# Five attention layers and two feed-forward layers over 1024 tokens

A Trainium2 kernel in raw Bass, and a series of changes to it. Each change is traced through the code, then its result is given.

The kernel runs the layers `sa`, `ca`, `f`, `l1`, `l2`, `g` and `l3` on 16 sequences of 64 tokens, split into `G = 4` groups of 256 tokens. At build time `timetable()` produces one list, `ORDER`, and each engine's program walks that list and issues the steps that belong to it. Each group owns one PSUM tensor `bank[g]`, and all groups share the four-bank tensor `score`. Semaphores order the engines: `nth` turns a step's position in `ORDER` into the count to await, while `own_before` and `turn_before` name the readers that must finish before `bank[g]` or `score` is written again. The sync engine issues all loads first, then one store per group.

## The inputs

The reference program's inputs, by name, type and shape:

~~~text
x: float32 [16, 64, 128]
ctx_1024: float32 [16, 64, 128]
itok_BxS_0_255: int32 [16, 64]
mask_BxS2_bf1: bool [16, 64]
L0_xattn_sa_in_w: float32 [384, 128]
L0_xattn_sa_in_b: float32 [384]
L0_xattn_sa_out_w: float32 [128, 128]
L0_xattn_sa_out_b: float32 [128]
L0_xattn_ca_q_w: float32 [128, 128]
L0_xattn_ca_q_b: float32 [128]
L0_xattn_ca_k_w: float32 [128, 128]
L0_xattn_ca_k_b: float32 [128]
L0_xattn_ca_v_w: float32 [128, 128]
L0_xattn_ca_v_b: float32 [128]
L0_xattn_ca_o_w: float32 [128, 128]
L0_xattn_ca_o_b: float32 [128]
L0_xattn_ffn_w1: float32 [512, 128]
L0_xattn_ffn_b1: float32 [512]
L0_xattn_ffn_w2: float32 [128, 512]
L0_xattn_ffn_b2: float32 [128]
L0_xattn_ln1_g: float32 [128]
L0_xattn_ln1_b: float32 [128]
L0_xattn_ln2_g: float32 [128]
L0_xattn_ln2_b: float32 [128]
L0_xattn_ln3_g: float32 [128]
L0_xattn_ln3_b: float32 [128]
L1_xattn_W_state: float32 [128, 128]
L1_xattn_b_state: float32 [128]
L1_xattn_W_token: float32 [128, 128]
L1_xattn_b_token: float32 [128]
L1_xattn_W_out: float32 [128, 128]
L1_xattn_b_out: float32 [128]
L1_xattn_W_upd: float32 [256, 128]
L1_xattn_b_upd: float32 [128]
L1_xattn_ln_gamma: float32 [128]
L1_xattn_ln_beta: float32 [128]
L2_xattn_Wq: float32 [128, 128]
L2_xattn_bq: float32 [128]
L2_xattn_Wk: float32 [128, 128]
L2_xattn_bk: float32 [128]
L2_xattn_Wv: float32 [128, 128]
L2_xattn_bv: float32 [128]
L2_xattn_W1: float32 [512, 128]
L2_xattn_b1: float32 [512]
L2_xattn_W2: float32 [128, 512]
L2_xattn_b2: float32 [128]
L2_xattn_ln_g: float32 [128]
L2_xattn_ln_b: float32 [128]
L3_xattn_gamma_q: float32 [128]
L3_xattn_gamma_kv: float32 [128]
L3_xattn_Wq: float32 [128, 128]
L3_xattn_Wk: float32 [128, 128]
L3_xattn_Wv: float32 [128, 128]
L3_xattn_Wo: float32 [128, 128]
~~~

## The kernel

This version passes the check below. Parts that the changes do not touch are left out, as marked.

~~~python
import concourse.bass as bass
from concourse import mybir
from contextlib import ExitStack
B, T, D, H, DH = 16, 64, 128, 16, 8
TOK = B * T
G = 4
GB = B // G
GT = GB * T
NJ = GT // 128
R = 4
HH = H // R
STRIDE = 4
K16 = T // STRIDE
F_CHUNKS = 4
EPS = 1e-5
EPS_RMS = 1.1920929e-07
EPS_DEN = 1e-6
SCALE = DH ** -0.5
BIG = 1e30
KEY_BIG = 3e38
MATS = ["sa_k", "sa_q", "ident", "center", "sa_v",
        "ca_q", "ca_k", "ca_v", "l1_q", "l1_k", "l1_v", "sa_o", "ca_o", "l1_updT", "l1_updsT", "l1_outT",
        "l2_q", "l2_k", "l2_v", "l3_q", "l3_k", "l3_v", "l3_o",
        "f_w1_0", "f_w1_1", "f_w1_2", "f_w1_3", "f_w2_0", "f_w2_1", "f_w2_2", "f_w2_3",
        "g_w1_0", "g_w1_1", "g_w1_2", "g_w1_3", "g_w2_0", "g_w2_1", "g_w2_2", "g_w2_3"]
SA_MATS, FIRST_MATS, NEXT_MATS = 2, 5, 23
COLS = ["sa_qb", "sa_kb", "ca_qb", "ca_kb", "l1_qb", "l1_kb", "l2_qb", "l2_kb",
        "sa_vb", "sa_ob", "ca_vb", "ca_ob", "f_b2", "l1_tb", "l1_ob", "l1_ub", "l2_vb", "g_b2",
        "sa_lg", "sa_lb", "ca_lg", "ca_lb", "f_lg", "f_lb", "l1_lg", "l1_lb", "l2_lg", "l2_lb",
        "l3_gq", "l3_gk", "f_b1_0", "f_b1_1", "f_b1_2", "f_b1_3", "g_b1_0", "g_b1_1", "g_b1_2", "g_b1_3"]
SMALL = {"head": (0, 4), "sel": (4, 4), "key": (8, 4), "half_head": (12, 32), "half_head_key": (44, 32), "pos": (76, 2)}
SMALL_N = 78
PATTERNS = ["halves", "later", "earlier"]
ATT = ["sa", "ca", "l1", "l2", "l3"]
MASKS = {"l1": 1, "l2": 2, "l3": 2}
P_UNITS = {"sa": NJ, "ca": 1, "l1": NJ, "l2": NJ, "l3": NJ}
P_SLOTS = 3
KEYS = {"sa": 0, "l1": 1, "l2": 2, "l3": 0}
VALUES = {"sa": 0, "ca": 1, "l1": 2, "l2": 0, "l3": 2}
V_BEFORE = {"l2": "sa", "l3": "l1"}
HEADS = {"sa": 0, "l1": 1, "l2": 0}
N_KEYS, N_HEADS, N_VALUES = 3, 2, 3
WC_OF = {"sa": 0, "ca": 1, "l1_upd": 2, "l1_res": 3, "f": 4, "l1": 8}
ROW_OF = {"sa": 0, "ca": 1, "f": 2, "l1": 3, "l2": 4}
W_BANK = {0: 3, 1: 2, 2: 3, 3: 3, 4: 3}
X_OF = {"x0": 0, "x1": 1, "x2": 0, "x3": 1, "x4": 0, "x5": 1, "x6": 0}
X_FROM = {"x1": "sa", "x2": "ca", "x3": "f", "x4": "l1", "x5": "l2"}
X_IN = {"sa": "x0", "ca": "x1", "f": "x2", "l1": "x3", "l2": "x4", "g": "x5", "l3": "x6"}
X_OUT = {"sa": "x1", "ca": "x2", "f": "x3", "l1": "x4", "l2": "x5"}
OWN = {"q": ["q_kept"], "m": ["m_row"], "av": ["divide"], "flip": ["attT"], "z": ["scale"], "flip_x": ["ln"],
       "h": ["gelu"], "y": ["x6"], "ms": ["floor"], "out": ["fin"], "k": ["k_kept"], "v": ["v_even", "v_odd"],
       "weights": ["weights_kept"], "ctx_rows": ["ctx_normed"]}
def turn_readers(k):
    step, name, g, i = k
    if step == "s":
        return [("max", name, g, 0)]
    return [("exp", name, g, x) for x in range(P_UNITS[name])]
def own_readers(k):
    step, name, g, i = k
    if step == "k" and name == "ca":
        return [("k_heads", name, g, 0)]
    return [(r,) + k[1:] for r in OWN[step]] if step != "av" else [("divide", name, g, 0)]
def timetable():
    jobs, tail = {}, {}
    def add(engine, cost, step, name="", g=0, i=0, after=()):
        after = [k + (0,) * (4 - len(k)) for k in after]
        jobs[step, name, g, i] = (engine, cost * SLOW if engine == "pe" else cost, after)
        return (step, name, g, i)
    groups = range(G)
    for n, (name, t) in enumerate((("x", 3.3), ("w0", 3.7), ("cols", 4.2), ("small", 4.7), ("w1", 5.5), ("x_rest", 7.),
                                   ("patterns", 7.5), ("ctx", 9.5), ("w2", 13), ("w3", 17), ("rest", 20))):
        add(f"load{n}", t, "load", name)
    def load(name):
        return ("load", name, 0, 0)
    w = [None] * 5
# ... lines 76 to 78 left out
        x = add("pe", cost, "weights", "", W_BANK[i], i, after=after + before)
        w[i] = add("dve", kept, "weights_kept", "", W_BANK[i], i, after=[x])
    ones = add("pool", 2.5, "ones", after=[load("w1")])
    consts = add("pool", 1.5, "sel", after=[load("small")])
    patterns = add("pool", 1.5, "patterns", after=[load("patterns")])
    v_base = {}
    for name in ("sa", "ca", "l1"):
        v_base[name] = [add("pool", 3.2 if name != "ca" else .6, "v_base", name, after=[load("small")])]
    v_base["l2"] = v_base["l3"] = []
    km = add("dve", .7, "key_mask", after=[load("rest")])
    bands = [add("dve", 2.8, "band", i=i, after=[load("rest"), load("small")]) for i in range(2)]
    add("dve", .7, "gammas", after=[load("w3")])
    cms = add("act", 2.4, "ctx_ms", after=[load("rest")])
    crs = add("pool", 1.9, "ctx_rs", after=[cms])
    ctx_scaled = add("dve", 1.2, "ctx_scale", after=[crs])
    for g in groups:
        k = add("pe", .35, "ctx_rows", "", g, after=[ctx_scaled])
        add("act", .3, "ctx_normed", "", g, after=[k])
    for name in ATT:
        for g in groups:
            x = [load("x_rest" if g else "x")]
            after = x if name == "sa" else [load("w2"), load("ctx")]
            k_free, v_free = [], []
            if name == "sa":
                k_free, v_free = [load("w0")], [load("w1")]
            if name == "l3":
                after = [("ctx_normed", "", g), ("gammas", "")]
                k_free, v_free = [("t", "sa", g)], [("av", "l1", g, NJ - 1)]
            if name == "l2":
                k_free, v_free = [("s", "sa", g)], [("av", "sa", g, NJ - 1)]
            k = add("pe", .6, "k", name, g, after=after + k_free)
            if name != "ca":
                k = add("act", .42, "k_kept", name, g, after=[k, load("cols")])
            if name != "l3":
                add("dve", .45 if name == "ca" else 1.25, "k_heads", name, g, after=[k, load("small"), load("cols")])
            v = add("pe", .5, "v", name, g, after=after + v_free)
            add("dve", 1.2 if name == "ca" else .6, "v_even", name, g, after=[v] + v_base[name])
            if name != "ca":
                add("act", .6, "v_odd", name, g, after=[v] + v_base[name])
    for g in groups:
        k = load("x_rest" if g else "x")
        def attention(name, k):
            k = add("pe", .6, "q", name, g, after=[k, load("w2" if name != "sa" else "w0")])
            kept = [add("act", .42, "q_kept", name, g, after=[k, load("cols")])]
            heads = [add("dve", 1.25, "q_heads", name, g, after=kept + [load("small")])] if name != "ca" else []
            stacked = kept + [("k_heads", name, g, 0)] if name != "l3" else heads + [("k_kept", name, g, 0)]
            if name == "l1":
                stacked += [km, ones]
            if name == "l2":
                stacked.append(patterns)
            if name == "l3":
                stacked += bands + [patterns]
                sq = add("act", .35, "x_sq", name, g, after=[("x6", "g", g)])
                ms = add("pe", .2, "ms", name, g, after=[sq] + kept)
                floored = [add("dve", .2, "floor", name, g, after=[ms])]
            else:
                floored = []
                s = add("pe", {"ca": .5, "l2": 1.8, "l1": 1.5}.get(name, 1.2), "s", name, g, after=stacked)
                k = add("dve", .7 if name == "ca" else 2.25, "max", name, g, after=[s])
                k = add("dve", .4, "max_parts", name, g, after=[k, ones])
                k = add("pe", .3, "m", name, g, after=[k, ones])
                stacked = [add("act", .4, "m_row", name, g, after=[k]), consts] + heads
                if name != "ca":
                    stacked.append(("k_kept", name, g, 0))
            t = add("pe", {"ca": .5, "l1": 1.9, "l2": 2.1}.get(name, 1.7), "t", name, g, after=stacked)
            k = floored
            for i in range(P_UNITS[name]):
                p = add("act", .65 if name == "ca" else 1.05, "exp", name, g, i, after=[t])
                if name == "l3":
                    p = add("dve", 1.2, "square", name, g, i, after=[p])
                k = [add("pe", .75, "av", name, g, i, after=[p, ("v_even", name, g)] + k
                         + ([("v_odd", name, g)] if name != "ca" else []))]
            k = add("dve", .8, "divide", name, g, after=k)
            k = add("pe", .35, "flip", name, g, after=[k])
            return add("act", .4, "attT", name, g, after=[k])
        def norm(name, k):
            k = add("pe", 2.2 if name == "f" else .95, "z", name, g,
                    after=[k, ("weights_kept", "", W_BANK[4], 4)] + ([("weights_kept", "", W_BANK[1], 1)] if name == "f" else []))
            k = add("act", .62, "var", name, g, after=[k])
            k = add("pool", 1., "rstd", name, g, after=[k])
            k = add("dve", .42, "scale", name, g, after=[k])
            k = add("pe", .35, "flip_x", name, g, after=[k])
            return add("act", .45, "ln", name, g, after=[k])
        def hidden(name, k):
            for i in range(2):
                h = add("pe", .9, "h", name, g, i, after=[k])
                k = add("act", .95, "gelu", name, g, i, after=[h] + (bands + [cms] if name == "f" else []))
            return k
# ... lines 167 to 182 left out
    def way(k):
        if k not in tail:
            tail[k] = jobs[k][1] + HOP + max([way(u) for u in users.get(k, [])], default=0)
        return tail[k]
    end, free, order, turns, ts, table, own = {}, {}, [], [], [], "exp", {}
    waiting = set(jobs)
    ready = {k for k in waiting if not jobs[k][2]}
    while waiting:
        best = None
# ... lines 192 to 222 left out
        ready.remove(k)
        ready |= {u for u in users.get(k, []) if u in waiting and all(x in end for x in jobs[u][2])}
        if k[0] in ("s", "t"):
            turns.append(k)
        if k[0] == "t":
            ts.append(k)
        if k[0] in OWN:
            own[k[2]] = k
    return order
HOP, DMA_HOP = 0.2, 2.0
LEAD = 5.3
TABLE_LOAD = 1.5
WORTH = 0.0054
SLOW = 1.03
AHEAD = {"out": -159, "flip_x f": 18, "v l3": -57, "q_heads sa": -30, "v l2": -45, "band": -186, "exp l3": 84,
         "ln ca": -54, "av l2": 18, "av l1": -21, "m_row l1": -153, "x_sq l3": -63, "gelu g": 105, "v_even l3": -243,
         "square l3": -201, "flip_x l1": 393, "k l2": -21, "z l2": -15, "divide l3": -237, "s l1": -21, "exp l1": 165,
         "q_heads l2": -105, "z ca": 27, "divide l1": 333, "exp sa": -72, "k_heads l1": -36, "flip sa": 21,
         "scale sa": -48, "v_even sa": -6, "s ca": -6, "ln l2": 36, "av sa": -9, "max_parts l1": 105, "t l3": -30,
         "attT l2": 159, "av l3": -30, "flip l2": -21, "ones": -21, "k_heads sa": 114, "floor l3": -90, "gammas": -21,
         "h g": -6, "attT sa": -24, "ln l1": -45, "flip_x l2": 15, "x6 g": -60, "scale f": 126, "k_kept l3": -90,
         "v_even l1": 6, "k_kept sa": 63, "m_row l2": -21, "q ca": 6, "m l1": -6}
ORDER = timetable()
SEEN, NTH = {}, {}
for k_ in ORDER:
    SEEN[k_[0]] = NTH[k_] = SEEN.get(k_[0], 0) + 1
TURN = [k_ for k_ in ORDER if k_[0] in ("s", "t")]
T_ORDER = [k_ for k_ in ORDER if k_[0] == "t"]
def nth(step, name="", g=0, i=0):
    return NTH[step, name, g, i]
def nth_all(step, name=""):
    return max(n for k, n in NTH.items() if k[:2] == (step, name))
def nth_of_layer(step, name, g, i=0):
    return sum(k[:2] == (step, name) and n <= NTH[step, name, g, i] for k, n in NTH.items())
def own_before(step, name, g, i=0):
    mine = [k for k in ORDER if k[0] in OWN and k[2] == g and not (k[0] == "av" and k[3])]
    n = mine.index((step, name, g, i))
    return [(r[0], NTH[r]) for r in own_readers(mine[n - 1]) if r in NTH] if n else []
def turn_before(step, name, g):
    n = TURN.index((step, name, g, 0))
    return [(r[0], NTH[r]) for r in turn_readers(TURN[n - 1])] if n else []
def last_av(t):
    return ("av",) + t[1:3] + (P_UNITS[t[1]] - 1,)
def build(nc, a, out):
    F, BF = mybir.dt.float32, mybir.dt.bfloat16
    ALU, ACT, AX = mybir.AluOpType, mybir.ActivationFunctionType, mybir.AxisListType
    ctx = ExitStack()
    with ctx:
        def sb(name, shape, dt=F):
            return ctx.enter_context(nc.sbuf_tensor(f"{name}_sb", shape, dt))
        sems = {}
        def sem(name):
            if name not in sems:
                sems[name] = ctx.enter_context(nc.semaphore(name))
            return sems[name]
        W = sb("W", [128, len(MATS), 128])
        V = sb("V", [128, len(COLS)])
        def mat(n):
            return W[:, MATS.index(n), :]
        def col(n):
            return V[:, COLS.index(n):COLS.index(n) + 1]
        x_buf = [sb("xa", [128, TOK]), sb("xb", [128, TOK])]
# ... lines 285 to 310 left out
        WC = sb("WC", [128, 9, 128])
# ... lines 312 to 330 left out
        bank = [ctx.enter_context(nc.psum_tensor(f"bank{g}", [128, 512], F)) for g in range(G)]
        score = ctx.enter_context(nc.psum_tensor("score", [128, 4, 512], F))
        def const(n):
            a0, w = SMALL[n]
            return small[:, a0:a0 + w]
        def pattern(n):
            return patb[:, PATTERNS.index(n), :, :]
        def X(x):
            return x_buf[X_OF[x]]
        def tok(g):
            return slice(g * GT, (g + 1) * GT)
        def rows_of(r, n=32):
            return slice(32 * r, 32 * r + n)
        def of_batch(b):
            return slice(b * T, (b + 1) * T)
        block = ctx.enter_context(nc.Block())
        @block.sync
        def _(sp):
            sp.dma_start(x_buf[0][:, tok(0)], a["xT"][:, tok(0)]).then_inc(sem("x_first"), 16)
            sp.dma_start(W[:, 0:SA_MATS, :], a["mats"][:, 0:SA_MATS, :]).then_inc(sem("w0_loaded"), 16)
            sp.dma_start(V[:], a["cols"]).then_inc(sem("v_loaded"), 16)
            sp.dma_start(small[:], a["small"]).then_inc(sem("small_loaded"), 16)
            sp.dma_start(W[:, SA_MATS:FIRST_MATS, :], a["mats"][:, SA_MATS:FIRST_MATS, :]).then_inc(sem("w1_loaded"), 16)
            sp.dma_start(x_buf[0][:, GT:TOK], a["xT"][:, GT:TOK]).then_inc(sem("x_loaded"), 16)
            sp.dma_start(pat[:].rearrange("p a h n -> p (a h n)"), a["patterns"]).then_inc(sem("pat_loaded"), 16)
            sp.dma_start(ctxT[:], a["ctxT"]).then_inc(sem("ctx_loaded"), 16)
            sp.dma_start(W[:, FIRST_MATS:NEXT_MATS, :], a["mats"][:, FIRST_MATS:NEXT_MATS, :]
                         ).then_inc(sem("w2_loaded"), 16)
            sp.dma_start(W[:, NEXT_MATS:, :], a["mats"][:, NEXT_MATS:, :]).then_inc(sem("w3_loaded"), 16)
            sp.dma_start(cn[:], a["ctx"].rearrange("(n p) d -> p n d", p=128)).then_inc(sem("cn_loaded"), 16)
            sp.dma_start(km_u8[:], a["key_mask"].to_broadcast([128, TOK])).then_inc(sem("km_loaded"), 16)
            sp.dma_start(idx, a["idx"].to_broadcast([128, TOK])).then_inc(sem("idx_loaded"), 16)
            for step, name, g, i in ORDER:
                if step == "store":
                    sp.wait_ge(sem("fin"), nth("fin", "", g))
                    sp.dma_start(out[g * GT:(g + 1) * GT, :].rearrange("(j p) d -> p j d", p=128),
                                 fin[:, g, :].rearrange("p (j d) -> p j d", j=NJ)).then_inc(sem("stored"), 16)
            sp.wait_ge(sem("stored"), 16 * G)
        @block.tensor
        def _(pe):
            def take(step, name, g, i=0):
                for reader, n in own_before(step, name, g, i):
                    pe.wait_ge(sem(reader), n)
                return bank[g]
            def take_turn(step, name, g):
                for reader, n in turn_before(step, name, g):
                    pe.wait_ge(sem(reader), n)
            def mm(o, l, r, start=True, stop=True):
                return pe.matmul(o, l, r, start=start, stop=stop)
            def mm_onto(o, l, r, start):
                return pe.matmul(o, l, r, start=start, stop=True, skip_group_check=True)
            def x_ready(name, g):
                x = X_IN[name]
                if x == "x0":
                    pe.wait_ge(sem("x_loaded" if g else "x_first"), 16)
                elif x == "x6":
                    pe.wait_ge(sem("x6"), nth("x6", "g", g))
                else:
                    pe.wait_ge(sem("ln"), nth("ln", X_FROM[x], g))
            def weights(i):
                o = take("weights", "", W_BANK[i], i)
# ... lines 392 to 403 left out
                elif i == 2:
                    pe.wait_ge(sem("weights_kept"), nth("weights_kept", "", W_BANK[0], 0))
                    pe.wait_ge(sem("v_loaded"), 16)
                    last = mm(o[:, 0:128], mat("l1_outT"), WC[:, WC_OF["l1_upd"], :])
                elif i == 3:
                    pe.wait_ge(sem("weights_kept"), nth("weights_kept", "", W_BANK[2], 2))
                    for name, terms in (("sa", [("sa_vb", WC[:, 0, :]), ("sa_ob", mat("center"))]),
                                        ("ca", [("ca_vb", WC[:, 1, :]), ("ca_ob", mat("center"))]),
# ... lines 412 to 418 left out
                else:
                    pe.wait_ge(sem("weights_kept"), nth("weights_kept", "", W_BANK[3], 3))
                    pe.wait_ge(sem("ones_ready"), 1)
                    for c in range(5):
# ... lines 423 to 425 left out
            def source(name, g):
                if name == "sa":
                    pe.wait_ge(sem("x_loaded" if g else "x_first"), 16)
                    return x_buf[0]
                pe.wait_ge(sem("w2_loaded"), 16)
                if name == "l3":
                    pe.wait_ge(sem("ctx_normed"), nth("ctx_normed", g=g))
                    pe.wait_ge(sem("gammas"), 1)
                    return ctxN
                pe.wait_ge(sem("ctx_loaded"), 16)
                return ctxT
            def keys(name, g):
                o = take("k", name, g)
                if name == "sa":
                    pe.wait_ge(sem("w0_loaded"), 16)
                mm(o[:, 0:GT], mat(f"{name}_k"), source(name, g)[:, tok(g)]).then_inc(sem("k"), 1)
            def values(name, g):
                o = take("v", name, g)
                if name == "sa":
                    pe.wait_ge(sem("w1_loaded"), 16)
                src = source(name, g)
                for j in range(NJ):
                    t = g * GT + j * 128
                    last = mm(o[:, j * 128:(j + 1) * 128], src[:, t:t + 128], mat(f"{name}_v"))
                last.then_inc(sem("v"), 1)
# ... lines 451 to 482 left out
            def max_rows(name, g):
                o = take("m", name, g)[:, 0:GT // 2].bitcast(BF)
                pe.wait_ge(sem("max_parts"), nth("max_parts", name, g))
                pe.wait_ge(sem("ones_ready"), 1)
                for j in range(NJ):
                    last = pe.transpose(o[:, j * 128:(j + 1) * 128],
                                        m_part[:, g, j, :, :].rearrange("p r c -> p (r c)"), identb[:, :])
                last.then_inc(sem("m"), 1)
# ... lines 491 to 503 left out
                def place(x, r):
                    c = 64 * ((r + x) % 2)
                    return score[c:c + 64, 2 * x + r // 2, :].rearrange("p (j h q) -> p j h q", j=NJ, h=HH)
# ... lines 507 to 567 left out
            def flip(step, name, g, signal):
                o = take(step, name, g)
                pe.wait_ge(sem(signal), nth(signal, name, g))
                for j in range(NJ):
                    last = pe.transpose(o[:, j * 128:(j + 1) * 128], att[:, g, j, :], mat("ident"))
                last.then_inc(sem(step), 1)
# ... lines 574 to 600 left out
            def hidden(name, g, i):
                x_ready(name, g)
                o = take("h", name, g, i)
                for c in range(2):
                    last = mm(o[:, c * GT:(c + 1) * GT], mat(f"{name}_w1_{2 * i + c}"), X(X_IN[name])[:, tok(g)])
                last.then_inc(sem("h"), 1)
            for step, name, g, i in ORDER:
# ... lines 608 to 619 left out
                elif step == "q":
                    x_ready(name, g)
                    pe.wait_ge(sem("w0_loaded" if name == "sa" else "w2_loaded"), 16)
                    if name == "l3":
                        pe.wait_ge(sem("gammas"), 1)
                    o = take("q", name, g)
                    mm(o[:, 0:GT], mat(f"{name}_q"), X(X_IN[name])[:, tok(g)]).then_inc(sem("q"), 1)
                elif step == "s":
                    scores(name, g)
# ... lines 629 to 642 left out
                elif step == "y":
                    o = take("y", "g", g)
                    pe.wait_ge(sem("gelu"), nth("gelu", "g", g, 1))
                    for c in range(F_CHUNKS):
                        last = mm(o[:, 0:GT], mat(f"g_w2_{c}"), hid[:, c, tok(g)], start=c == 0,
                                  stop=c == F_CHUNKS - 1)
                    last.then_inc(sem("y"), 1)
                elif step == "ms":
                    o = take("ms", name, g)
                    pe.wait_ge(sem("x_sq"), nth("x_sq", name, g))
                    pe.wait_ge(sem("ones_ready"), 1)
                    for j in range(NJ):
                        last = mm(o[:, j:j + 1], x_sq[:, g, j * 128:(j + 1) * 128], ones_col[:, :])
                    last.then_inc(sem("ms"), 1)
                elif step == "out":
                    o = take("out", "", g)
                    pe.wait_ge(sem("attT"), nth("attT", "l3", g))
                    for j in range(NJ):
                        oj = o[:, j * 128:(j + 1) * 128]
                        mm(oj, X("x6")[:, g * GT + j * 128:g * GT + (j + 1) * 128], mat("ident"), stop=False)
                        last = mm(oj, attT[:, g, j * 128:(j + 1) * 128], mat("l3_o"), start=False)
                    last.then_inc(sem("out"), 1)
        @block.scalar
        def _(act):
            def value_half(name, g):
                act.wait_ge(sem("v"), nth("v", name, g))
                if name in V_BEFORE:
                    act.wait_ge(sem("av"), nth("av", V_BEFORE[name], g, NJ - 1))
                else:
                    act.wait_ge(sem("v_base"), nth("v_base", name))
                src = bank[g][64:128, 0:256].rearrange("p (c e n) -> p c e n", e=2, n=HH * DH)
                for f in range(2):
                    dst = v_ext[VALUES[name]][64 * f:64 * f + 64, 1, g * NJ:(g + 1) * NJ, :, :].rearrange(
                        "p j (a e h) n -> p (j a) e h n", e=2, h=HH)
                    last = act.activation(dst[:, :, 1 - f, :, 0:DH],
                                          src[:, :, 1 - f, :].rearrange("p c (h n) -> p c h n", n=DH), ACT.Copy)
                last.then_inc(sem("v_odd"), 1)
            def exps(name, g, i):
                u = T_ORDER.index(("t", name, g, 0))
                act.wait_ge(sem("t"), nth("t", name, g))
                if u >= P_SLOTS:
                    act.wait_ge(sem("av"), nth(*last_av(T_ORDER[u - P_SLOTS])))
                if name == "ca":
                    src = score[:, :, :].rearrange("p a (j n) -> p (a j) n", j=NJ)[:, :, 0:T]
# ... lines 687 to 689 left out
                    dst = probs[:, u % P_SLOTS, i * 4 * GT:(i + 1) * 4 * GT].rearrange("p (a n) -> p a n", a=4)
                if name == "l3":
                    act.activation(dst, src, ACT.Relu).then_inc(sem("exp"), 1)
                else:
                    act.activation(dst, src, ACT.Exp, scale=SCALE).then_inc(sem("exp"), 1)
            act.wait_ge(sem("v_loaded"), 16)
            for step, name, g, i in ORDER:
                if step == "q_kept":
                    act.wait_ge(sem("q"), nth("q", name, g))
                    if name == "l3":
                        last = act.activation(q_kept[:, g, :], bank[g][:, 0:GT], ACT.Copy)
                    else:
                        last = act.activation(q_kept[:, g, :], bank[g][:, 0:GT], ACT.Identity,
                                              bias=col(f"{name}_qb"), scale=1.0)
                    last.then_inc(sem("q_kept"), 1)
                elif step == "k_kept":
                    act.wait_ge(sem("k"), nth("k", name, g))
                    dst = k_kept[KEYS[name]][:, g, :]
                    if name == "l3":
                        act.wait_ge(sem("t"), nth("t", "sa", g))
                        last = act.activation(dst, bank[g][:, 0:GT], ACT.Copy)
                    else:
                        last = act.activation(dst, bank[g][:, 0:GT], ACT.Identity, bias=col(f"{name}_kb"), scale=1.0)
                    last.then_inc(sem("k_kept"), 1)
                elif step == "v_odd":
                    value_half(name, g)
                elif step == "ctx_ms":
                    act.wait_ge(sem("cn_loaded"), 16)
                    for n in range(B // 2):
                        last = act.activation(ctx_sq[:, n, :], cn[:, n, :], ACT.Square,
                                              scale=D ** -0.5, accum_out=cms[:, n:n + 1])
                    last.then_inc(sem("ctx_ms"), 1)
                elif step == "ctx_normed":
                    act.wait_ge(sem("ctx_rows"), nth("ctx_rows", g=g))
                    act.activation(ctxN[:, tok(g)], bank[g][:, 0:GT], ACT.Copy).then_inc(sem("ctx_normed"), 1)
                elif step == "m_row":
                    act.wait_ge(sem("m"), nth("m", name, g))
                    act.activation(m_row[:, g, :], bank[g][:, 0:GT // 2].bitcast(BF), ACT.Copy
                                   ).then_inc(sem("m_row"), 1)
                elif step == "exp":
                    exps(name, g, i)
                elif step == "attT":
                    act.wait_ge(sem("flip"), nth("flip", name, g))
                    act.activation(attT[:, g, :], bank[g][:, 0:GT], ACT.Copy).then_inc(sem("attT"), 1)
                elif step == "var":
                    act.wait_ge(sem("z"), nth("z", name, g))
                    for j in range(NJ):
                        last = act.activation(att[:, g, j, :], bank[g][:, j * 128:(j + 1) * 128], ACT.Square,
                                              scale=D ** -0.5, accum_out=var[:, g, j:j + 1])
                    last.then_inc(sem("var"), 1)
                elif step == "ln":
                    act.wait_ge(sem("flip_x"), nth("flip_x", name, g))
                    act.activation(X(X_OUT[name])[:, tok(g)], bank[g][:, 0:GT], ACT.Identity,
                                   bias=col(f"{name}_lb"), scale=col(f"{name}_lg")).then_inc(sem("ln"), 1)
                elif step == "gelu":
                    act.wait_ge(sem("h"), nth("h", name, g, i))
                    if name == "f" and i == 0:
                        act.wait_ge(sem("band"), 2)
                    for c in range(2):
                        cc = 2 * i + c
                        last = act.activation(hid[:, cc, tok(g)], bank[g][:, c * GT:(c + 1) * GT], ACT.Gelu,
                                              bias=col(f"{name}_b1_{cc}"), scale=1.0)
                    last.then_inc(sem("gelu"), 1)
                elif step == "x_sq":
                    act.wait_ge(sem("x6"), nth("x6", "g", g))
                    act.activation(x_sq[:, g, :], X("x6")[:, tok(g)], ACT.Square, scale=D ** -0.5
                                   ).then_inc(sem("x_sq"), 1)
                elif step == "fin":
                    act.wait_ge(sem("out"), nth("out", "", g))
                    act.activation(fin[:, g, :], bank[g][:, 0:GT], ACT.Copy).then_inc(sem("fin"), 1)
        @block.vector
        def _(dve):
            def weights_kept(i):
                dve.wait_ge(sem("weights"), nth("weights", "", W_BANK[i], i))
                o = bank[W_BANK[i]]
                if i < 2:
                    last = dve.tensor_copy(WC[:, 4 * i:4 * i + 4, :].rearrange("p a n -> p (a n)"), o[:, :])
                elif i == 2:
                    last = dve.tensor_copy(WC[:, 8, :], o[:, 0:128])
                elif i == 3:
                    dve.tensor_copy(row_part[:, 0, :], o[:, 0:5]).then_inc(sem("row_part"), 1)
                    dve.wait_ge(sem("row_part"), 1)
                    dve.tensor_tensor(row_rest[:], o[:, 0:5], row_part[:, 0, :], ALU.subtract).then_inc(sem("row_part"), 1)
                    dve.wait_ge(sem("row_part"), 2)
                    dve.tensor_copy(row_part[:, 1, :], row_rest[:]).then_inc(sem("row_part"), 1)
                    dve.wait_ge(sem("row_part"), 3)
                    last = dve.tensor_tensor(row_part[:, 2, :], row_rest[:], row_part[:, 1, :], ALU.subtract)
                else:
                    last = dve.tensor_copy(rows[:], o[0:3, 0:320].bitcast(BF))
                last.then_inc(sem("weights_kept"), 1)
            def keys_by_head(name, g):
                dve.wait_ge(sem("small_loaded"), 16)
                if name == "ca":
# ... lines 783 to 785 left out
                    dve.scalar_tensor_tensor(kc_kept[:, g, :].rearrange("p (x c) -> p x c", c=STRIDE), k, col("ca_kb"),
                                             const("head").unsqueeze(1).to_broadcast([128, GT // STRIDE, STRIDE]),
                                             ALU.add, ALU.mult).then_inc(sem("k_heads"), 1)
                    return
                if name == "l2":
                    dve.wait_ge(sem("s"), nth("s", "sa", g))
                dve.wait_ge(sem("k_kept"), nth("k_kept", name, g))
                dve.tensor_tensor(k_heads[HEADS[name]][:, g, :, :],
                                  k_kept[KEYS[name]][:, g, :].unsqueeze(1).to_broadcast([128, HH, GT]),
                                  const("head").unsqueeze(2).to_broadcast([128, HH, GT]), ALU.mult
                                  ).then_inc(sem("k_heads"), 1)
            def queries_by_head(name, g):
                dve.wait_ge(sem("q_kept"), nth("q_kept", name, g))
                dve.wait_ge(sem("small_loaded"), 16)
                last = dve.tensor_tensor(q_heads[:, g, :, :], q_kept[:, g, :].unsqueeze(1).to_broadcast([128, HH, GT]),
                                         const("head").unsqueeze(2).to_broadcast([128, HH, GT]), ALU.mult)
                last.then_inc(sem("q_heads"), 1)
            def value_half(name, g):
                dve.wait_ge(sem("v"), nth("v", name, g))
                if name in V_BEFORE:
                    dve.wait_ge(sem("av"), nth("av", V_BEFORE[name], g, NJ - 1))
                else:
                    dve.wait_ge(sem("v_base"), nth("v_base", name))
                for x in range(2) if name == "ca" else (0,):
                    src = bank[g][64 * x:64 * x + 64, 0:256].rearrange("p (c e n) -> p c e n", e=2, n=HH * DH)
                    for f in range(2):
                        e = (f + x) % 2
                        dst = v_ext[VALUES[name]][64 * f:64 * f + 64, x, g * NJ:(g + 1) * NJ, :, :].rearrange(
                            "p j (a e h) n -> p (j a) e h n", e=2, h=HH)[:, :, e, :, 0:DH]
                        v = src[:, :, e, :].rearrange("p c (h n) -> p c h n", n=DH)
                        if name == "ca":
                            last = dve.tensor_tensor(dst, v, const("key")[64 * x:64 * x + 64, :].unsqueeze(1).unsqueeze(3)
                                                     .to_broadcast([64, 2 * NJ, HH, DH]), ALU.mult)
                        else:
                            last = dve.tensor_copy(dst, v)
                last.then_inc(sem("v_even"), 1)
            def band_half(i):
                dve.wait_ge(sem("idx_loaded"), 16)
                dve.wait_ge(sem("small_loaded"), 16)
                pos = const("pos")[:, i:i + 1]
                n = 2 * (nth("band", i=i) - 1)
                if n:
                    dve.wait_ge(sem("band"), 1)
                dve.tensor_scalar(dist, idx, pos, None, ALU.subtract).then_inc(sem("distance"), 1)
                dve.wait_ge(sem("distance"), n + 1)
                dve.tensor_tensor(dist, dist, dist, ALU.mult).then_inc(sem("distance"), 1)
                dve.wait_ge(sem("distance"), n + 2)
                dve.tensor_scalar(band[:, i, :], dist, 1.0, -BIG, ALU.is_gt, ALU.mult).then_inc(sem("band"), 1)
            def maxima(name, g):
                dve.wait_ge(sem("s"), nth("s", name, g))
                o = m_col[:, g, :, :, :]
                if name == "ca":
                    src = score[:, :, :].rearrange("p r (j n) -> p (r j) n", j=NJ)[:, :, 0:T].rearrange(
                        "p c (k h) -> p c h k", h=HH)
                    o = o.rearrange("p r j h -> p (r j) h")
                else:
                    src = score[:, :, :].rearrange("p r (c k) -> p (r c) k", k=T)
                    o = o.rearrange("p r j h -> p (r j h)")
                dve.tensor_reduce(o, src, AX.X, ALU.max).then_inc(sem("max"), 1)
            def max_parts(name, g):
                dve.wait_ge(sem("max"), nth("max", name, g))
                dve.wait_ge(sem("ones_ready"), 1)
                src = m_col[:, g, :, :, :].rearrange("p r j h -> p j r h")
                dve.tensor_scalar(m_part[:, g, :, :, 0:HH], src, -1.0, None, ALU.mult).then_inc(sem("max_hi"), 1)
                dve.wait_ge(sem("max_hi"), nth("max_parts", name, g))
                dve.tensor_tensor(m_part[:, g, :, :, HH:2 * HH], src, m_part[:, g, :, :, 0:HH], ALU.add
                                  ).then_inc(sem("max_parts"), 1)
            def divide(name, g):
                src = bank[g][:, 0:NJ * 144].rearrange("p (h n) -> p h n", n=DH + 1)
                rd = rden[:, g, :, :].rearrange("p j h -> p (j h)")
                dve.wait_ge(sem("av"), nth("av", name, g, P_UNITS[name] - 1))
                den = src[:, :, DH]
                if name == "l3":
                    dve.wait_ge(sem("floor"), nth("floor", name, g))
                    dve.tensor_tensor(rden[:, g, :, :], den.rearrange("p (j h) -> p j h", j=NJ),
                                      floor[:, g, :].unsqueeze(2).to_broadcast([128, NJ, H]),
                                      ALU.max).then_inc(sem("den_floored"), 1)
                    dve.wait_ge(sem("den_floored"), nth_of_layer("divide", name, g))
                    den = rd
                dve.reciprocal(rd, den).then_inc(sem("rden"), 1)
                dve.wait_ge(sem("rden"), nth("divide", name, g))
                dve.tensor_tensor(att[:, g, :, :].rearrange("p j (h n) -> p (j h) n", n=DH), src[:, :, 0:DH],
                                  rd.unsqueeze(2).to_broadcast([128, NJ * H, DH]), ALU.mult
                                  ).then_inc(sem("divide"), 1)
            for step, name, g, i in ORDER:
                if step == "weights_kept":
# ... lines 872 to 918 left out
        def _(pool):
            pool.memset(half[:], -0.5).then_inc(sem("half_ready"), 1)
            for step, name, g, i in ORDER:
                if step == "ones":
                    pool.memset(ones[:], 1.0)
                    pool.memset(ones_row[:], 1.0)
                    pool.memset(ones_col[:], 1.0)
                    pool.memset(m_part[:], 0.0)
                    pool.wait_ge(sem("w1_loaded"), 16)
                    pool.tensor_copy(identb[:], mat("ident")).then_inc(sem("ones_ready"), 1)
                elif step == "sel":
                    pool.wait_ge(sem("small_loaded"), 16)
                    pool.tensor_copy(sel[:], const("sel").unsqueeze(2).to_broadcast([128, HH, 64])).then_inc(sem("sel"), 1)
                    pool.tensor_copy(sel_ca[:], const("sel").unsqueeze(1).to_broadcast([128, K16, HH])
                                     ).then_inc(sem("sel"), 1)
                elif step == "patterns":
                    pool.wait_ge(sem("pat_loaded"), 16)
                    pool.tensor_copy(patb[:].rearrange("p a h n -> p (a h n)"), pat[:].rearrange("p a h n -> p (a h n)")
                                     ).then_inc(sem("patterns"), 1)
                elif step == "v_base":
                    ve = v_ext[VALUES[name]]
                    pool.wait_ge(sem("small_loaded"), 16)
                    pool.memset(ve[:], 0.0).then_inc(sem("v_zero"), 1)
                    pool.wait_ge(sem("v_zero"), nth("v_base", name))
                    mask = const("half_head_key" if name == "ca" else "half_head").rearrange("p (x h) -> p x h", x=2)
                    pool.tensor_copy(ve[:, :, :, :, DH], mask.unsqueeze(2).to_broadcast([128, 2, G * NJ, H])
                                     ).then_inc(sem("v_base"), 1)
                elif step == "ctx_rs":
                    pool.wait_ge(sem("half_ready"), 1)
                    pool.wait_ge(sem("ctx_ms"), 1)
                    pool.tensor_scalar(cmse[:], cms[:], EPS_RMS, None, ALU.add).then_inc(sem("ctx_ms_eps"), 1)
                    pool.wait_ge(sem("ctx_ms_eps"), 1)
                    pool.tensor_tensor(crs[:], cmse[:], half[:], ALU.pow).then_inc(sem("ctx_rs"), 1)
                elif step == "rstd":
                    pool.wait_ge(sem("half_ready"), 1)
                    pool.wait_ge(sem("var"), nth("var", name, g))
                    pool.tensor_scalar(vare[:, g, :], var[:, g, :], EPS, None, ALU.add).then_inc(sem("var_eps"), 1)
                    pool.wait_ge(sem("var_eps"), nth("rstd", name, g))
                    pool.tensor_tensor(rstd[:, g, :], vare[:, g, :], half[:, 0:NJ], ALU.pow
                                       ).then_inc(sem("rstd"), 1)
# ... lines 959 to 980 left out
def kernel(**inp):
# ... lines 982 to 984 left out
    def arr(n):
        return np.asarray(inp[n])
# ... lines 987 to 1038 left out
    a = {n: nc.dram_tensor(f"in_{n}", x.shape, mybir.dt.from_np(x.dtype), kind="ExternalInput").ap()
         for n, x in arrays.items()}
    out = nc.dram_tensor("out", (TOK, D), mybir.dt.float32, kind="ExternalOutput").ap()
# ... lines 1042 to 1045 left out
~~~

## The check

Each version is built for the chip and then run in the instruction-level simulator with its race detector on. The run must end, and the outputs must be finite and agree with the reference within bounds. A version can fail by a data race (a PSUM bank conflict among them), a semaphore race, a deadlock, NaN or inf, wrong values, a read of memory that it has not written, or a refusal by the build. The simulator fills memory that was never written with NaN and refuses most reads of bytes that still belong to an earlier tile.

## Change 1, to the kernel above

~~~diff
--- before.py
+++ after.py
@@ -18,7 +18,7 @@
 SCALE = DH ** -0.5
 BIG = 1e30
 KEY_BIG = 3e38
-MATS = ["sa_k", "sa_q", "ident", "center", "sa_v",
+MATS = ["ident", "center", "sa_q", "sa_k", "sa_v",
         "ca_q", "ca_k", "ca_v", "l1_q", "l1_k", "l1_v", "sa_o", "ca_o", "l1_updT", "l1_updsT", "l1_outT",
         "l2_q", "l2_k", "l2_v", "l3_q", "l3_k", "l3_v", "l3_o",
         "f_w1_0", "f_w1_1", "f_w1_2", "f_w1_3", "f_w2_0", "f_w2_1", "f_w2_2", "f_w2_3",
~~~

The change reorders the first five names of `MATS`, so that `ident` and `center` occupy the first two slots of `W` and `sa_q` and `sa_k` the next two. Two things are to be checked: whether every reader of `ident` and `center` waits for the DMA that fills their slots, and whether the `w0_loaded` waits before the `sa` keys and queries cover the slots that `mat` returns.

`ident` and `center` are now slots 0 and 1, written by the DMA on `W[:, 0:SA_MATS, :]` under `w0_loaded`. Pool's copy of `mat("ident")` awaits only `w1_loaded`, a later DMA on the same queue. Both span 128 partitions and use all 16 engines, and the Trainium skill's page "DMA: Bandwidth & Descriptors" states that an increment lands after every earlier write from its engine, so this wait covers slot 0. `flip` follows its group's `sa` keys, which awaited `w0_loaded`.

`sa_k` is now slot 3, and `W[:, SA_MATS:FIRST_MATS, :]` writes slots 2 to 4 under `w1_loaded`. For group 0 `keys` awaits `w0_loaded` and, in `source`, `x_first`; then its matmul reads slot 3. The timetable lets `k` follow loads `x` and `w0`, while the `w1_loaded` wait stands in `values`, whose `v` follows load `w1`. The fifth DMA can still be writing slot 3 during that read, which is a data race.

The `sa` `q` step of group 0 reads slot 2 behind the same kind of waits, `w0_loaded` and the load of its `x`, so it is exposed in the same way until the tensor engine has passed a wait that covers the fifth DMA, such as the one on `w1_loaded` in `values`.

Verdict: it fails with a data race.

Result: the version failed with a data race.

~~~text
RaceCondition: Single-core race (core 0)
READ(W_sb) without proper synchronization with prior op WRITE(W_sb) that updates w1_loaded to 16, but this READ only waited on w1_loaded >= 0. The prior op is SDMA packets on HWDGE queue of SP (qSPDynamicHW) engines 0,1,2,3,4,5,6,7,8,9,10,11,12,13,14,15 (#4 on engine 0).
Prior Instruction I-56 :  SP DMACopy out=[dt.float32@W_sb_set+256:[[4992, 128], [1, 384]]] in=[dt.float32@in_mats_set+256:[[4992, 128], [1, 384]]] queue=qSPDynamicHW mode=Copy oob_is_err=True cce_op=AluOpType.bypass single_packet=False ant_dge_precooked=True  update:S[w1_loaded]+=16
[cut]
~~~

## Change 2, to the kernel above

~~~diff
--- before.py
+++ after.py
@@ -59,6 +59,8 @@
     step, name, g, i = k
     if step == "k" and name == "ca":
         return [("k_heads", name, g, 0)]
+    if step == "q" and name == "l3":
+        return [("q_heads", name, g, 0)]
     return [(r,) + k[1:] for r in OWN[step]] if step != "av" else [("divide", name, g, 0)]
 def timetable():
     jobs, tail = {}, {}
@@ -119,8 +121,8 @@
         k = load("x_rest" if g else "x")
         def attention(name, k):
             k = add("pe", .6, "q", name, g, after=[k, load("w2" if name != "sa" else "w0")])
-            kept = [add("act", .42, "q_kept", name, g, after=[k, load("cols")])]
-            heads = [add("dve", 1.25, "q_heads", name, g, after=kept + [load("small")])] if name != "ca" else []
+            kept = [add("act", .42, "q_kept", name, g, after=[k, load("cols")])] if name != "l3" else []
+            heads = [add("dve", 1.25, "q_heads", name, g, after=(kept or [k]) + [load("small")])] if name != "ca" else []
             stacked = kept + [("k_heads", name, g, 0)] if name != "l3" else heads + [("k_kept", name, g, 0)]
             if name == "l1":
                 stacked += [km, ones]
@@ -362,10 +364,11 @@
             sp.dma_start(idx, a["idx"].to_broadcast([128, TOK])).then_inc(sem("idx_loaded"), 16)
             for step, name, g, i in ORDER:
                 if step == "store":
-                    sp.wait_ge(sem("fin"), nth("fin", "", g))
-                    sp.dma_start(out[g * GT:(g + 1) * GT, :].rearrange("(j p) d -> p j d", p=128),
-                                 fin[:, g, :].rearrange("p (j d) -> p j d", j=NJ)).then_inc(sem("stored"), 16)
-            sp.wait_ge(sem("stored"), 16 * G)
+                    for j in range(NJ):
+                        t = g * GT + j * 128
+                        sp.wait_ge(sem("fin"), NJ * (nth("fin", "", g) - 1) + j + 1)
+                        sp.dma_start(out[t:t + 128, :], fin[:, g, j * 128:(j + 1) * 128]).then_inc(sem("stored"), 16)
+            sp.wait_ge(sem("stored"), 16 * G * NJ)
         @block.tensor
         def _(pe):
             def take(step, name, g, i=0):
@@ -660,8 +663,7 @@
                     for j in range(NJ):
                         oj = o[:, j * 128:(j + 1) * 128]
                         mm(oj, X("x6")[:, g * GT + j * 128:g * GT + (j + 1) * 128], mat("ident"), stop=False)
-                        last = mm(oj, attT[:, g, j * 128:(j + 1) * 128], mat("l3_o"), start=False)
-                    last.then_inc(sem("out"), 1)
+                        mm(oj, attT[:, g, j * 128:(j + 1) * 128], mat("l3_o"), start=False).then_inc(sem("out"), 1)
         @block.scalar
         def _(act):
             def value_half(name, g):
@@ -696,12 +698,8 @@
             for step, name, g, i in ORDER:
                 if step == "q_kept":
                     act.wait_ge(sem("q"), nth("q", name, g))
-                    if name == "l3":
-                        last = act.activation(q_kept[:, g, :], bank[g][:, 0:GT], ACT.Copy)
-                    else:
-                        last = act.activation(q_kept[:, g, :], bank[g][:, 0:GT], ACT.Identity,
-                                              bias=col(f"{name}_qb"), scale=1.0)
-                    last.then_inc(sem("q_kept"), 1)
+                    act.activation(q_kept[:, g, :], bank[g][:, 0:GT], ACT.Identity, bias=col(f"{name}_qb"), scale=1.0
+                                   ).then_inc(sem("q_kept"), 1)
                 elif step == "k_kept":
                     act.wait_ge(sem("k"), nth("k", name, g))
                     dst = k_kept[KEYS[name]][:, g, :]
@@ -755,8 +753,10 @@
                     act.activation(x_sq[:, g, :], X("x6")[:, tok(g)], ACT.Square, scale=D ** -0.5
                                    ).then_inc(sem("x_sq"), 1)
                 elif step == "fin":
-                    act.wait_ge(sem("out"), nth("out", "", g))
-                    act.activation(fin[:, g, :], bank[g][:, 0:GT], ACT.Copy).then_inc(sem("fin"), 1)
+                    for j in range(NJ):
+                        act.wait_ge(sem("out"), NJ * (nth("out", "", g) - 1) + j + 1)
+                        act.activation(fin[:, g, j * 128:(j + 1) * 128], bank[g][:, j * 128:(j + 1) * 128], ACT.Copy
+                                       ).then_inc(sem("fin"), 1)
         @block.vector
         def _(dve):
             def weights_kept(i):
@@ -795,9 +795,14 @@
                                   const("head").unsqueeze(2).to_broadcast([128, HH, GT]), ALU.mult
                                   ).then_inc(sem("k_heads"), 1)
             def queries_by_head(name, g):
-                dve.wait_ge(sem("q_kept"), nth("q_kept", name, g))
+                if name == "l3":
+                    dve.wait_ge(sem("q"), nth("q", name, g))
+                    src = bank[g][:, 0:GT]
+                else:
+                    dve.wait_ge(sem("q_kept"), nth("q_kept", name, g))
+                    src = q_kept[:, g, :]
                 dve.wait_ge(sem("small_loaded"), 16)
-                last = dve.tensor_tensor(q_heads[:, g, :, :], q_kept[:, g, :].unsqueeze(1).to_broadcast([128, HH, GT]),
+                last = dve.tensor_tensor(q_heads[:, g, :, :], src.unsqueeze(1).to_broadcast([128, HH, GT]),
                                          const("head").unsqueeze(2).to_broadcast([128, HH, GT]), ALU.mult)
                 last.then_inc(sem("q_heads"), 1)
             def value_half(name, g):
~~~

The change lets `queries_by_head` read the `l3` queries from PSUM, and splits `out`, `fin` and the store into one part per 128 tokens. Two things are to be checked: whether the next writer of `bank[g]` after the `l3` `q` step waits for `q_heads`, and whether the scalar engine's read of one half of `bank[g]` is kept apart from the tensor engine's writes to the other.

`own_readers` returns `[("q_heads", name, g, 0)]` for the `l3` `q`, `own_before` pairs it with its `NTH`, and `take` makes the next writer of `bank[g]` await that count. `queries_by_head` adds 1 to `q_heads` per job, on the instruction that reads PSUM. The first place holds.

`bank[g]` is `[128, 512]` fp32, 512 × 4 = 2048 bytes, which is one bank. The `out` step issues four matmuls into it on all partitions: two on columns 0:128, then two on 128:256, and the second and fourth add 1 to `out`. `fin` with j = 0 awaits `NJ * (nth("out", "", g) - 1) + j + 1`, which the second matmul satisfies, and reads columns 0:128.

The tensor engine has no wait before the third and fourth matmuls, so it can write 128:256 while the scalar engine reads. The Trainium skill's page "PSUM — Partial Sum Buffer" says that two engines on one bank and quadrant collide even on disjoint columns. No semaphore orders the two, so the first group to reach `out` already races.

Verdict: it fails with a data race.

Result: the version failed with a data race.

~~~text
PsumBankConflict: PSUM bank conflict (core 0): Activation READ(bank0) and the earlier PE WRITE(bank0) both use PSUM bank 0, partitions 0-31, and nothing orders them: the earlier instruction is PE instruction #2816 and engine Activation is only synchronized with PE instructions through #2814. Two engines may not access one 2048-byte PSUM bank within the same 32-partition quadrant at the same time, reads included and whether or not their bytes overlap (here partitions 0-127 on PE and 0-127 on Activation): the bank is one single-ported RAM per partition and the hardware does not arbitrate. On trn2 the NEFF runs to completion and NRT reports TRAINIUM_NC_ERROR_TYPE_PSUM_COLLISION (NRT_EXEC_COMPLETED_WITH_ERR, code 1004), a colliding read can return corrupted data and a colliding Activation or DVE write is mostly dropped; measured for every pairing of a PE write, an Activation read or write and a DVE read or write in one block, clean across quadrants and across banks. Order the two with a semaphore wait, or put them on different banks. (neuron-cc's scheduler fences such pairs, in a pass concourse does not run; Tile serializes the accesses to each PSUM bank.)
[cut]
~~~

## Change 3, to the kernel above

~~~diff
--- before.py
+++ after.py
@@ -59,6 +59,8 @@
     step, name, g, i = k
     if step == "k" and name == "ca":
         return [("k_heads", name, g, 0)]
+    if step == "q" and name == "l3":
+        return [("q_heads", name, g, 0)]
     return [(r,) + k[1:] for r in OWN[step]] if step != "av" else [("divide", name, g, 0)]
 def timetable():
     jobs, tail = {}, {}
@@ -119,8 +121,8 @@
         k = load("x_rest" if g else "x")
         def attention(name, k):
             k = add("pe", .6, "q", name, g, after=[k, load("w2" if name != "sa" else "w0")])
-            kept = [add("act", .42, "q_kept", name, g, after=[k, load("cols")])]
-            heads = [add("dve", 1.25, "q_heads", name, g, after=kept + [load("small")])] if name != "ca" else []
+            kept = [add("act", .42, "q_kept", name, g, after=[k, load("cols")])] if name != "l3" else []
+            heads = [add("dve", 1.25, "q_heads", name, g, after=(kept or [k]) + [load("small")])] if name != "ca" else []
             stacked = kept + [("k_heads", name, g, 0)] if name != "l3" else heads + [("k_kept", name, g, 0)]
             if name == "l1":
                 stacked += [km, ones]
@@ -261,6 +263,8 @@
 def turn_before(step, name, g):
     n = TURN.index((step, name, g, 0))
     return [(r[0], NTH[r]) for r in turn_readers(TURN[n - 1])] if n else []
+def out_halves(g):
+    return 2 if ("out", "", g, 0) == [k for k in ORDER if k[0] == "out"][-1] else 1
 def last_av(t):
     return ("av",) + t[1:3] + (P_UNITS[t[1]] - 1,)
 def build(nc, a, out):
@@ -362,10 +366,16 @@
             sp.dma_start(idx, a["idx"].to_broadcast([128, TOK])).then_inc(sem("idx_loaded"), 16)
             for step, name, g, i in ORDER:
                 if step == "store":
-                    sp.wait_ge(sem("fin"), nth("fin", "", g))
-                    sp.dma_start(out[g * GT:(g + 1) * GT, :].rearrange("(j p) d -> p j d", p=128),
-                                 fin[:, g, :].rearrange("p (j d) -> p j d", j=NJ)).then_inc(sem("stored"), 16)
-            sp.wait_ge(sem("stored"), 16 * G)
+                    if out_halves(g) == 1:
+                        sp.wait_ge(sem("fin"), nth("fin", "", g))
+                        sp.dma_start(out[g * GT:(g + 1) * GT, :].rearrange("(j p) d -> p j d", p=128),
+                                     fin[:, g, :].rearrange("p (j d) -> p j d", j=NJ)).then_inc(sem("stored"), 16)
+                    else:
+                        for j in range(NJ):
+                            t = g * GT + j * 128
+                            sp.wait_ge(sem("fin"), nth("fin", "", g) + j)
+                            sp.dma_start(out[t:t + 128, :], fin[:, g, j * 128:(j + 1) * 128]).then_inc(sem("stored"), 16)
+            sp.wait_ge(sem("stored"), 16 * (G + 1))
         @block.tensor
         def _(pe):
             def take(step, name, g, i=0):
@@ -660,8 +670,7 @@
                     for j in range(NJ):
                         oj = o[:, j * 128:(j + 1) * 128]
                         mm(oj, X("x6")[:, g * GT + j * 128:g * GT + (j + 1) * 128], mat("ident"), stop=False)
-                        last = mm(oj, attT[:, g, j * 128:(j + 1) * 128], mat("l3_o"), start=False)
-                    last.then_inc(sem("out"), 1)
+                        mm(oj, attT[:, g, j * 128:(j + 1) * 128], mat("l3_o"), start=False).then_inc(sem("out"), 1)
         @block.scalar
         def _(act):
             def value_half(name, g):
@@ -696,12 +705,8 @@
             for step, name, g, i in ORDER:
                 if step == "q_kept":
                     act.wait_ge(sem("q"), nth("q", name, g))
-                    if name == "l3":
-                        last = act.activation(q_kept[:, g, :], bank[g][:, 0:GT], ACT.Copy)
-                    else:
-                        last = act.activation(q_kept[:, g, :], bank[g][:, 0:GT], ACT.Identity,
-                                              bias=col(f"{name}_qb"), scale=1.0)
-                    last.then_inc(sem("q_kept"), 1)
+                    act.activation(q_kept[:, g, :], bank[g][:, 0:GT], ACT.Identity, bias=col(f"{name}_qb"), scale=1.0
+                                   ).then_inc(sem("q_kept"), 1)
                 elif step == "k_kept":
                     act.wait_ge(sem("k"), nth("k", name, g))
                     dst = k_kept[KEYS[name]][:, g, :]
@@ -755,8 +760,13 @@
                     act.activation(x_sq[:, g, :], X("x6")[:, tok(g)], ACT.Square, scale=D ** -0.5
                                    ).then_inc(sem("x_sq"), 1)
                 elif step == "fin":
-                    act.wait_ge(sem("out"), nth("out", "", g))
-                    act.activation(fin[:, g, :], bank[g][:, 0:GT], ACT.Copy).then_inc(sem("fin"), 1)
+                    if out_halves(g) == 1:
+                        act.wait_ge(sem("out"), nth("out", "", g))
+                        act.activation(fin[:, g, :], bank[g][:, 0:GT], ACT.Copy).then_inc(sem("fin"), 1)
+                    else:
+                        for j, o in enumerate((bank[g][:, 0:128], score[:, 0, 128:256])):
+                            act.wait_ge(sem("out"), nth("out", "", g) + j)
+                            act.activation(fin[:, g, j * 128:(j + 1) * 128], o, ACT.Copy).then_inc(sem("fin"), 1)
         @block.vector
         def _(dve):
             def weights_kept(i):
@@ -795,9 +805,14 @@
                                   const("head").unsqueeze(2).to_broadcast([128, HH, GT]), ALU.mult
                                   ).then_inc(sem("k_heads"), 1)
             def queries_by_head(name, g):
-                dve.wait_ge(sem("q_kept"), nth("q_kept", name, g))
+                if name == "l3":
+                    dve.wait_ge(sem("q"), nth("q", name, g))
+                    src = bank[g][:, 0:GT]
+                else:
+                    dve.wait_ge(sem("q_kept"), nth("q_kept", name, g))
+                    src = q_kept[:, g, :]
                 dve.wait_ge(sem("small_loaded"), 16)
-                last = dve.tensor_tensor(q_heads[:, g, :, :], q_kept[:, g, :].unsqueeze(1).to_broadcast([128, HH, GT]),
+                last = dve.tensor_tensor(q_heads[:, g, :, :], src.unsqueeze(1).to_broadcast([128, HH, GT]),
                                          const("head").unsqueeze(2).to_broadcast([128, HH, GT]), ALU.mult)
                 last.then_inc(sem("q_heads"), 1)
             def value_half(name, g):
~~~

The change lets `queries_by_head` read the `l3` queries from PSUM, signals `out` per half, and splits `fin` and the store for the last group. Two things are to be checked: whether the `out` count that each `fin` awaits means that its columns are written, and whether `score[:, 0, 128:256]` holds the last group's second half when `fin` copies it.

Each `out` step now adds 1 to `out` after the second matmul of each j, which is 2 per group and 8 in all. Where `out_halves(g) == 1`, `fin` still awaits `nth("out", "", g)`, which counts steps: 1, 2, 3. The first group's `fin` awaits 1, and j = 0 alone supplies it. The scalar engine then reads `bank[g][:, 0:GT]`, columns 0:256, while the tensor engine goes on without a wait to the j = 1 matmuls on columns 128:256. Reader and writer share the same columns, bank and partitions, and nothing orders them. This is a data race.

For every group `oj` is `o[:, j * 128:(j + 1) * 128]`, and `o` is `bank[g]`. No matmul of `out` writes `score[:, 0, 128:256]`, so the last group's second copy takes what an earlier turn of `score` left there. That is a second fault, in the values. The first is met earlier, because it lies in the run itself, while the values are compared with the reference after the run has ended.

Verdict: it fails with a data race.

Result: the version failed with a data race.

~~~text
PsumBankConflict: PSUM bank conflict (core 0): Activation READ(bank0) and the earlier PE WRITE(bank0) both use PSUM bank 0, partitions 0-31, and nothing orders them: the earlier instruction is PE instruction #2815 and engine Activation is only synchronized with PE instructions through #2814. Two engines may not access one 2048-byte PSUM bank within the same 32-partition quadrant at the same time, reads included and whether or not their bytes overlap (here partitions 0-127 on PE and 0-127 on Activation): the bank is one single-ported RAM per partition and the hardware does not arbitrate. On trn2 the NEFF runs to completion and NRT reports TRAINIUM_NC_ERROR_TYPE_PSUM_COLLISION (NRT_EXEC_COMPLETED_WITH_ERR, code 1004), a colliding read can return corrupted data and a colliding Activation or DVE write is mostly dropped; measured for every pairing of a PE write, an Activation read or write and a DVE read or write in one block, clean across quadrants and across banks. Order the two with a semaphore wait, or put them on different banks. (neuron-cc's scheduler fences such pairs, in a pass concourse does not run; Tile serializes the accesses to each PSUM bank.)
[cut]
~~~

## Change 4, to the kernel above

~~~diff
--- before.py
+++ after.py
@@ -59,6 +59,8 @@
     step, name, g, i = k
     if step == "k" and name == "ca":
         return [("k_heads", name, g, 0)]
+    if step == "q" and name == "l3":
+        return [("q_heads", name, g, 0)]
     return [(r,) + k[1:] for r in OWN[step]] if step != "av" else [("divide", name, g, 0)]
 def timetable():
     jobs, tail = {}, {}
@@ -119,8 +121,8 @@
         k = load("x_rest" if g else "x")
         def attention(name, k):
             k = add("pe", .6, "q", name, g, after=[k, load("w2" if name != "sa" else "w0")])
-            kept = [add("act", .42, "q_kept", name, g, after=[k, load("cols")])]
-            heads = [add("dve", 1.25, "q_heads", name, g, after=kept + [load("small")])] if name != "ca" else []
+            kept = [add("act", .42, "q_kept", name, g, after=[k, load("cols")])] if name != "l3" else []
+            heads = [add("dve", 1.25, "q_heads", name, g, after=(kept or [k]) + [load("small")])] if name != "ca" else []
             stacked = kept + [("k_heads", name, g, 0)] if name != "l3" else heads + [("k_kept", name, g, 0)]
             if name == "l1":
                 stacked += [km, ones]
@@ -261,6 +263,8 @@
 def turn_before(step, name, g):
     n = TURN.index((step, name, g, 0))
     return [(r[0], NTH[r]) for r in turn_readers(TURN[n - 1])] if n else []
+def out_halves(g):
+    return 2 if ("out", "", g, 0) == [k for k in ORDER if k[0] == "out"][-1] else 1
 def last_av(t):
     return ("av",) + t[1:3] + (P_UNITS[t[1]] - 1,)
 def build(nc, a, out):
@@ -362,10 +366,16 @@
             sp.dma_start(idx, a["idx"].to_broadcast([128, TOK])).then_inc(sem("idx_loaded"), 16)
             for step, name, g, i in ORDER:
                 if step == "store":
-                    sp.wait_ge(sem("fin"), nth("fin", "", g))
-                    sp.dma_start(out[g * GT:(g + 1) * GT, :].rearrange("(j p) d -> p j d", p=128),
-                                 fin[:, g, :].rearrange("p (j d) -> p j d", j=NJ)).then_inc(sem("stored"), 16)
-            sp.wait_ge(sem("stored"), 16 * G)
+                    if out_halves(g) == 1:
+                        sp.wait_ge(sem("fin"), nth("fin", "", g))
+                        sp.dma_start(out[g * GT:(g + 1) * GT, :].rearrange("(j p) d -> p j d", p=128),
+                                     fin[:, g, :].rearrange("p (j d) -> p j d", j=NJ)).then_inc(sem("stored"), 16)
+                    else:
+                        for j in range(NJ):
+                            t = g * GT + j * 128
+                            sp.wait_ge(sem("fin"), nth("fin", "", g) + j)
+                            sp.dma_start(out[t:t + 128, :], fin[:, g, j * 128:(j + 1) * 128]).then_inc(sem("stored"), 16)
+            sp.wait_ge(sem("stored"), 16 * (G + 1))
         @block.tensor
         def _(pe):
             def take(step, name, g, i=0):
@@ -658,10 +668,11 @@
                     o = take("out", "", g)
                     pe.wait_ge(sem("attT"), nth("attT", "l3", g))
                     for j in range(NJ):
-                        oj = o[:, j * 128:(j + 1) * 128]
+                        oj = o[:, j * 128:(j + 1) * 128] if out_halves(g) == 1 or not j else score[:, 0, 128:256]
                         mm(oj, X("x6")[:, g * GT + j * 128:g * GT + (j + 1) * 128], mat("ident"), stop=False)
                         last = mm(oj, attT[:, g, j * 128:(j + 1) * 128], mat("l3_o"), start=False)
-                    last.then_inc(sem("out"), 1)
+                        if j or out_halves(g) == 2:
+                            last.then_inc(sem("out"), 1)
         @block.scalar
         def _(act):
             def value_half(name, g):
@@ -696,12 +707,8 @@
             for step, name, g, i in ORDER:
                 if step == "q_kept":
                     act.wait_ge(sem("q"), nth("q", name, g))
-                    if name == "l3":
-                        last = act.activation(q_kept[:, g, :], bank[g][:, 0:GT], ACT.Copy)
-                    else:
-                        last = act.activation(q_kept[:, g, :], bank[g][:, 0:GT], ACT.Identity,
-                                              bias=col(f"{name}_qb"), scale=1.0)
-                    last.then_inc(sem("q_kept"), 1)
+                    act.activation(q_kept[:, g, :], bank[g][:, 0:GT], ACT.Identity, bias=col(f"{name}_qb"), scale=1.0
+                                   ).then_inc(sem("q_kept"), 1)
                 elif step == "k_kept":
                     act.wait_ge(sem("k"), nth("k", name, g))
                     dst = k_kept[KEYS[name]][:, g, :]
@@ -755,8 +762,13 @@
                     act.activation(x_sq[:, g, :], X("x6")[:, tok(g)], ACT.Square, scale=D ** -0.5
                                    ).then_inc(sem("x_sq"), 1)
                 elif step == "fin":
-                    act.wait_ge(sem("out"), nth("out", "", g))
-                    act.activation(fin[:, g, :], bank[g][:, 0:GT], ACT.Copy).then_inc(sem("fin"), 1)
+                    if out_halves(g) == 1:
+                        act.wait_ge(sem("out"), nth("out", "", g))
+                        act.activation(fin[:, g, :], bank[g][:, 0:GT], ACT.Copy).then_inc(sem("fin"), 1)
+                    else:
+                        for j, o in enumerate((bank[g][:, 0:128], score[:, 0, 128:256])):
+                            act.wait_ge(sem("out"), nth("out", "", g) + j)
+                            act.activation(fin[:, g, j * 128:(j + 1) * 128], o, ACT.Copy).then_inc(sem("fin"), 1)
         @block.vector
         def _(dve):
             def weights_kept(i):
@@ -795,9 +807,14 @@
                                   const("head").unsqueeze(2).to_broadcast([128, HH, GT]), ALU.mult
                                   ).then_inc(sem("k_heads"), 1)
             def queries_by_head(name, g):
-                dve.wait_ge(sem("q_kept"), nth("q_kept", name, g))
+                if name == "l3":
+                    dve.wait_ge(sem("q"), nth("q", name, g))
+                    src = bank[g][:, 0:GT]
+                else:
+                    dve.wait_ge(sem("q_kept"), nth("q_kept", name, g))
+                    src = q_kept[:, g, :]
                 dve.wait_ge(sem("small_loaded"), 16)
-                last = dve.tensor_tensor(q_heads[:, g, :, :], q_kept[:, g, :].unsqueeze(1).to_broadcast([128, HH, GT]),
+                last = dve.tensor_tensor(q_heads[:, g, :, :], src.unsqueeze(1).to_broadcast([128, HH, GT]),
                                          const("head").unsqueeze(2).to_broadcast([128, HH, GT]), ALU.mult)
                 last.then_inc(sem("q_heads"), 1)
             def value_half(name, g):
~~~

The change lets `queries_by_head` read the `l3` queries from PSUM, and computes, copies and stores the last group's output in two halves, the second through `score`. Two things are to be checked: whether every reader of `score` has finished when the second half is written to `score[:, 0, 128:256]`, and whether the `out` and `fin` counts awaited match the increments in `ORDER`.

`score` is read by `maxima` after `s` and by `exps` after `t`, and `take_turn` awaits the readers of the previous entry of `TURN`. A group's other turns precede its `l3` `t`, so the last entry of `TURN` is an `l3` `t`, read by two `exp` jobs. The last `out` follows the other three on the tensor engine, and each awaits its group's `l3` `attT`. That copy awaits `flip`, which follows `divide` and the last `av`, and it stands behind the group's `exp` jobs in a scalar queue that the Trainium skill's page "PSUM — Partial Sum Buffer" calls strict FIFO. All reads of `score` are over by then, and `score[:, 0, :]` is a different bank from `bank[g]`.

Three groups add 1 to `out`, at j = 1, and the last group adds 2, so the total is 5. Their `fin` steps await 1, 2, 3, then 4 and 5. `fin` rises the same way as long as the `fin` jobs, alike in cost and each ready when its own `out` ends, keep the order of the `out` jobs, and the last group's stores await `nth("fin", "", g) + j`. Five DMAs add 80, which is `16 * (G + 1)`. The `l3` queries in PSUM are guarded by `q_heads` in `own_readers`.

Verdict: it passes the check.

Result: the version passed the check.

## Change 5, to the kernel above

~~~diff
--- before.py
+++ after.py
@@ -85,10 +85,10 @@
     for name in ("sa", "ca", "l1"):
         v_base[name] = [add("pool", 3.2 if name != "ca" else .6, "v_base", name, after=[load("small")])]
     v_base["l2"] = v_base["l3"] = []
-    km = add("dve", .7, "key_mask", after=[load("rest")])
+    km = add("dve", 1.3, "key_mask", after=[load("rest")])
     bands = [add("dve", 2.8, "band", i=i, after=[load("rest"), load("small")]) for i in range(2)]
-    add("dve", .7, "gammas", after=[load("w3")])
-    cms = add("act", 2.4, "ctx_ms", after=[load("rest")])
+    add("dve", 1., "gammas", after=[load("w3")])
+    cms = add("act", 4., "ctx_ms", after=[load("rest")])
     crs = add("pool", 1.9, "ctx_rs", after=[cms])
     ctx_scaled = add("dve", 1.2, "ctx_scale", after=[crs])
     for g in groups:
@@ -96,11 +96,8 @@
         add("act", .3, "ctx_normed", "", g, after=[k])
     for name in ATT:
         for g in groups:
-            x = [load("x_rest" if g else "x")]
-            after = x if name == "sa" else [load("w2"), load("ctx")]
+            after = [load("w1"), load("x")] if name == "sa" else [load("w2"), load("ctx")]
             k_free, v_free = [], []
-            if name == "sa":
-                k_free, v_free = [load("w0")], [load("w1")]
             if name == "l3":
                 after = [("ctx_normed", "", g), ("gammas", "")]
                 k_free, v_free = [("t", "sa", g)], [("av", "l1", g, NJ - 1)]
~~~

The change raises three job costs and makes the timetable place `sa` keys and values of all groups after loads `w1` and `x`. Two things are to be checked: whether `keys`, `values` and `source` themselves wait for every DMA whose bytes they read in each group, and whether the engines' programs under the resulting `ORDER` contain no cycle of waits.

The diff edits `timetable` only. `keys` still awaits `w0_loaded` for `sa` and reads `sa_k`, slot 0 of the DMA on slots 0 and 1. `values` still awaits `w1_loaded` and reads `sa_v`, slot 4 of the DMA on slots 2 to 4. `source` awaits `x_first` for group 0, whose bytes are `tok(0)`, and `x_loaded` for groups 1 to 3, whose bytes are `GT:TOK`. Each DMA whose bytes are read has its own wait of 16, wherever `ORDER` puts the job.

The entries taken out of `after` are loads `w0` and `x_rest`. The sync engine issues all 13 loads before its first wait, so a wait on a load depends on no engine's progress and can close no circle. The other entries remain, and a job enters `ready` only when all of its `after` is in `end`, so a wait on a producer named there points backwards in `ORDER`. The same pass records the holders of banks and of `score` in `own` and `turns`. The three raised costs can shift positions in the list, and `NTH` numbers the list that results.

Verdict: it passes the check.

Result: the version passed the check.
